# A change to a kernel

A Trainium2 kernel in raw Bass. Each change is traced through the code before it is run; then its result is given, and at the end why.

## The kernel

This version passes the check below. Parts that the changes do not touch are left out, as marked.

~~~python
from contextlib import ExitStack
import numpy as np
import concourse.bass as bass
from concourse import mybir
F32 = mybir.dt.float32
BF16 = mybir.dt.bfloat16
I32 = mybir.dt.int32
ALU = mybir.AluOpType
ACT = mybir.ActivationFunctionType
AX = mybir.AxisListType
P = 128
ROUND = 1.5 * 2.0 ** 23
# ... lines 13 to 19 stand in the diff
    S = S_PAD - P
    D = 32
    H = C // D
    G = H // 4
    INNER = wg_t.shape[1]
    NC = INNER // 512
    IK = INNER // P
# ... lines 27 to 31 left out
    PART = W_ELEMS // PARTS
# ... lines 33 to 38 stand in the diff
    with ExitStack() as ctx:
        def sb(name, shape, dt=F32):
            return ctx.enter_context(nc.sbuf_tensor(name, shape, dt))
        def sem(name):
            return ctx.enter_context(nc.semaphore(name))
        wq = sb("wq", [P, KT_N, C])
        wk = sb("wk", [P, KT_N, C])
        wv = sb("wv", [P, KT_N, C])
        wp = sb("wp", [P, KT_N, C])
# ... lines 48 to 55 stand in the diff
        abs_scratch = rows_t[:, :, :, :].rearrange("p r k t -> p (r k t)")[:, 0:ABS_PART // 2].bitcast(BF16)
        q_bd = sb("q_bd", [P, G, 4, T])
        q_bd_more = sb("q_bd_more", [P, G, 4, T])
        ctx_tile = sb("ctx_tile", [P, KT_N, P])
        ctx_more = sb("ctx_more", [P, KT_N, P])
        k_t = sb("k_t", [P, G, P])
# ... lines 62 to 68 stand in the diff
        h2_int = k_t_more[0:T, :, :].rearrange("p g s -> p (g s)")[:, 0:C // 2].bitcast(BF16)
# ... lines 70 to 72 left out
        bp_b = sb("bp_b", [T, C])
        ident = sb("ident", [P, P])
        ident_b = sb("ident_b", [P, P], BF16)
# ... lines 76 to 83 left out
        stat = sb("stat", [T, B, 6])
        mv = sb("mv", [T, B, 2])
# ... lines 86 to 88 left out
        mv2 = sb("mv2", [T, 2])
        veps2 = sb("veps2", [T, 1])
        rstd2 = sb("rstd2", [T, 1])
# ... lines 92 to 95 left out
        row_max = sb("row_max", [T, H])
        den = sb("den", [T, H])
        rden = sb("rden", [T, H])
# ... lines 99 to 120 stand in the diff
        m_count = probs_flat[:, 0:S]
# ... lines 122 to 136 stand in the diff
        BANK_T, BANK_DOWN = 6, 7
        REACH_BANKS = (6, 7)
        score_banks = ps[0:T, 0:4, :].rearrange("p b (h s) -> p (b h) s", s=P)
        y_banks = ps[0:T, Y0:Y0 + 2, 0:8 * DV].rearrange("p b (h d) -> p b h d", d=DV)
        ld_mask, ld_x0, ld_x1, ld_x, ld_bias = (
            sem(n) for n in ("ld_mask", "ld_x0", "ld_x1", "ld_x", "ld_bias"))
        ld_wq, ld_wk, ld_wv, ld_wp = (sem(n) for n in ("ld_wq", "ld_wk", "ld_wv", "ld_wp"))
        ld_ffw = [sem(f"ld_ffw{m}") for m in range(3)]
# ... lines 145 to 147 left out
        ln_chain, veps_ready, rstd_ready = sem("ln_chain"), sem("veps_ready"), sem("rstd_ready")
        xn_ready, xnt_mm, xnt_ready, xbp_ready = (sem(n) for n in ("xn_ready", "xnt_mm", "xnt_ready", "xbp_ready"))
        q_mm, q_ready, k_mm, k_ready, v_mm, v_ready = (
# ... lines 151 to 159 left out
        av_mm, den_ready, rden_ready, y_ready = (sem(n) for n in ("av_mm", "den_ready", "rden_ready", "y_ready"))
# ... lines 161 to 163 left out
        h2_ready, xabs_ready, xclip_ready, xrec_ready, xscale_ready, xround_ready, xint_ready, xq_ready = (
# ... lines 165 to 169 left out
        ld_more1, ld_mmore1, madd1, k1_mm, k1_ready, s1_mm, max1 = (
            sem(n) for n in ("ld_more1", "ld_mmore1", "madd1", "k1_mm", "k1_ready", "s1_mm", "max1"))
        ld_more2, ld_mmore2, madd2, k2_mm, k2_ready, v2_mm, v2_ready, s2_mm, sub2_first, sub2, exp2, pt2_mm, av2 = (
            sem(n) for n in ("ld_more2", "ld_mmore2", "madd2", "k2_mm", "k2_ready", "v2_mm", "v2_ready", "s2_mm",
                             "sub2_first", "sub2", "exp2", "pt2_mm", "av2"))
        xqt_mm, xqt_ready, gate_mm, up_mm, silu_ready, hid_ready = (
            sem(n) for n in ("xqt_mm", "xqt_ready", "gate_mm", "up_mm", "silu_ready", "hid_ready"))
        (cg_ready, habs4_ready, habs_ready, hclip_ready, hrec_ready, hscale_ready, hround_left, hround_right,
# ... lines 178 to 186 stand in the diff
            return eng.value_load(info[0:1, bass.ds(2 * B + i, 1)], min_val=0, max_val=(MAX_TILES - 1) * B)
# ... lines 188 to 194 stand in the diff
                first = sp.value_load(info[0:1, bass.ds(i, 1)], min_val=0, max_val=S)
                return first if isinstance(tile, int) else nc.s_assert_within(
                    first + P * tile, 0, S,
                    skip_runtime_bounds_check_because="a further tile starts before the last unmasked position")
            def load_tile(i, at, dst, row, done, row_done):
                src = ctx_t[bass.ds(i, 1), :, bass.ds(at, P)].rearrange("b (k p) s -> p (b k) s", p=P)
                sp.dma_start(dst, src).then_inc(done, 16)
                sp.dma_start(row, mask[bass.ds(i, 1), bass.ds(at, P)]).then_inc(row_done, 16)
            sp.wait_ge(start_ready, 1)
# ... lines 204 to 216 stand in the diff
                    with sp.Fori(0, more) as j:
                        at = tile_start(i, j + 1)
                        sp.wait_ge(more_used, before * 2 + (j + 1))
                        load_tile(i, at, ctx_more[:, :, :], mask_row_more, ld_more1, ld_mmore1)
                if not last:
                    at = tile_start(i + 1, 0)
# ... lines 223 to 228 stand in the diff
                        at = tile_start(i, j + 1)
# ... lines 230 to 236 stand in the diff
            sp.dma_start(ffw[1][:, :].rearrange("p (k n) -> p k n", k=KT_N),
                         wu_t.rearrange("(k p) n -> p k n", p=P)).then_inc(ld_ffw[1], 16)
            step(2)
            sp.dma_start(ffw[2][:, :].rearrange("p (k n) -> p k n", k=IK),
                         wd_t.rearrange("(k p) n -> p k n", p=P)).then_inc(ld_ffw[2], 16)
# ... lines 242 to 252 stand in the diff
            pool.iota(pos_up, pattern=[[1, S]], base=1, channel_multiplier=0).then_inc(consts, 1)
            pool.memset(ident[:, :], 0.0).then_inc(consts, 1)
            pool.memset(ident_b[:, :], 0.0).then_inc(consts, 1)
# ... lines 256 to 264 left out
            pool.wait_ge(veps_ready, 2)
# ... lines 266 to 278 stand in the diff
            def weight_scale(m):
                pool.wait_ge(asum_ready, m + 1)
                pool.partition_all_reduce(abs_all[:, m:m + 1], abs_sum[:, m:m + 1], P,
                                          bass.bass_isa.ReduceOp.add).then_inc(aall_ready, 1)
                pool.wait_ge(aall_ready, m + 1)
                pool.tensor_scalar(w_mean[:, m:m + 1], abs_all[:, m:m + 1], 1.0 / (P * W_ELEMS), 1e-5,
                                   ALU.mult, ALU.max).then_inc(wmean_ready, 1)
# ... lines 286 to 305 left out
        def _(pe):
# ... lines 307 to 313 left out
            def transposes(bank, src, mm):
                dst = ps[:, bank, 0:KT_N * T].rearrange("p (k t) -> p k t", k=KT_N)
# ... lines 316 to 334 left out
            def scores(queries, keys, madd, mm, groups=range(G)):
                for g in groups:
# ... lines 337 to 342 left out
                    if g % 2 and mm[g // 2] is not None:
                        last.then_inc(mm[g // 2], 1)
            def probs_transposes(half):
                for g in (2 * half, 2 * half + 1):
# ... lines 347 to 358 stand in the diff
                    with pe.Fori(0, more) as j:
                        pe.wait_ge(ld_more1, (before + j + 1) * 16)
                        pe.wait_ge(k_ready, i + 1)
                        project_k(ctx_more, k1_mm)
                        pe.wait_ge(k1_ready, before + j + 1)
                        pe.wait_ge(madd1, before + j + 1)
                        scores(q_bd, k_t_more, mask_add_more, (None, s1_mm))
                        pe.wait_ge(max1, before + j + 1)
                pe.wait_ge(k_ready, i + 1)
                pe.wait_ge(madd_ready, i + 1)
                scores(q_bd, k_t, mask_add, scores_mm, range(0, G // 2))
                if not last:
                    pe.wait_ge(v_ready, i + 1)
                    pe.wait_ge(xn_ready, i + 2)
                    transposes(J1, xn, xnt_mm)
                if not first:
                    pe.wait_ge(y_ready, i)
                    transposes(J0, y, yt_mm)
                scores(q_bd, k_t, mask_add, scores_mm, range(G // 2, G))
                if not first:
# ... lines 379 to 389 stand in the diff
                        pe.wait_ge(x1_ready, i)
                    pe.wait_ge(ld_ctx, (i + 2) * 16)
                    project_k(ctx_tile, k_mm)
# ... lines 393 to 413 stand in the diff
                        project_k(ctx_more, k2_mm)
                        project_v(ctx_more, v2_mm)
                        pe.wait_ge(k2_ready, before + j + 1)
                        pe.wait_ge(madd2, before + j + 1)
                        scores(q_bd_more, k_t_more, mask_add_more, (None, s2_mm))
                        pe.wait_ge(exp2, before + j + 1)
                        probs_transposes(0)
# ... lines 421 to 436 stand in the diff
            pe.wait_ge(consts, 9)
# ... lines 438 to 448 left out
            pe.wait_ge(ld_wv, 16)
# ... lines 450 to 457 stand in the diff
            back(B - 2, load_more(pe, B - 2))
            more = front(B - 1, last=True)
            back(B - 1, more, last=True)
# ... lines 461 to 532 stand in the diff
                act.wait_ge(mm, count)
                act.activation(dst[:, :, :], ps[:, bank, 0:KT_N * T].rearrange("p (k t) -> p k t", k=KT_N),
                               ACT.Copy).then_inc(done, 1)
# ... lines 536 to 544 left out
            def step(i, first=False, last=False):
                more = load_more(act, i)
                if not last:
                    evacuate_t(J1, xn_t, xnt_mm, i + 2, xnt_ready)
                if not first:
                    evacuate_t(J0, y_t, yt_mm, i, yt_ready)
                for half in range(2):
# ... lines 552 to 595 stand in the diff
                step(2 * m, first=(m == 0))
                weight_abs(m)
                step(2 * m + 1)
            step(B - 2)
            step(B - 1, last=True)
# ... lines 601 to 615 stand in the diff
            dve.memset(v_aug[:, :, D:DV], 1.0)
            dve.memset(v_aug_more[:, :, D:DV], 1.0).then_inc(more_used, 1)
# ... lines 618 to 622 left out
            def find_reach(k, pos):
# ... lines 624 to 638 stand in the diff
            dve.wait_ge(consts, 2)
            find_reach(0, pos_down)
            dve.wait_ge(ld_x0, 16)
# ... lines 642 to 660 left out
            def block_q():
                for q in range(4):
                    rows = slice(q * D, (q + 1) * D)
                    last = dve.tensor_tensor(q_bd[rows, :, q, :],
# ... lines 665 to 673 left out
            def subtract_max(half, done):
                heads = slice(8 * half, 8 * half + 8)
# ... lines 676 to 697 left out
            add_v_bias(v_aug, v_ready)
# ... lines 699 to 705 stand in the diff
                dve.wait_ge(st2_ready, b + 1)
                dve.bn_aggr(mv2[:, :], stat2[:, :]).then_inc(mv2_ready, 1)
# ... lines 708 to 716 stand in the diff
                    .then_inc(xabs_ready, 1)
                dve.wait_ge(xabs_ready, b + 1)
# ... lines 719 to 725 stand in the diff
                dve.tensor_scalar(h2[:, :], h2[:, :], xscale[:, 0:1], ROUND, ALU.mult, ALU.add)\
                    .then_inc(xround_ready, 1)
                dve.wait_ge(xround_ready, b + 1)
# ... lines 729 to 736 stand in the diff
            def ternary(m, parts):
                for part in range(parts[0], parts[-1] + 2):
                    if part in parts:
# ... lines 740 to 742 left out
                        dve.tensor_scalar(tern_tmp[:, part % 2, :], ffw[m][:, part * PART:(part + 1) * PART],
                                          ROUND, 1.0, ALU.subtract, ALU.min).then_inc(tint_ready, 1)
# ... lines 745 to 749 left out
            def step(i, first=False, last=False, matrix=None, matrix_rest=None):
                more = load_more(dve, i)
# ... lines 752 to 835 left out
                dve.reciprocal(rden[:, :], den[:, :]).then_inc(rden_ready, 1)
                dve.wait_ge(rden_ready, i + 1)
                dve.tensor_tensor(y[:, :].rearrange("p (b h d) -> p b h d", b=2, d=D), y_banks[:, :, :, 0:D],
                                  rden[:, :].rearrange("p (b h) -> p b h", b=2).unsqueeze(3)
                                  .to_broadcast([T, 2, 8, D]), ALU.mult).then_inc(y_ready, 1)
            step(0, first=True)
            for m in range(3):
# ... lines 843 to 911 stand in the diff
    from concourse.bass_utils import run_bass_kernel_spmd
# ... lines 913 to 916 left out
    context, mask = np.asarray(ctx_1024), np.asarray(mask_BxS2_ik0)
    B, S, C = context.shape
# ... lines 919 to 922 left out
    arrays = {
# ... lines 924 to 928 left out
        "wg_t": by_rows(L0_ffn_w_gate), "wu_t": by_rows(L0_ffn_w_up), "wd_t": by_rows(L0_ffn_w_down),
    }
# ... lines 931 to 937 stand in the diff
~~~

## The check

Each version is built for the chip and then run in the instruction-level simulator with its race detector on. The run must end, and the outputs must be finite and agree with the reference within bounds. A version can fail by a data race, a semaphore race, a deadlock, NaN or inf, wrong values, a read of memory that it has not written, or a refusal by the build. The simulator fills memory that was never written with NaN and refuses most reads of bytes that still belong to an earlier tile.

## Change 1, to the kernel above

~~~diff
--- before.py
+++ after.py
@@ -13,7 +13,7 @@
 MASKED = -1e30
 LEAST_MAX = -1e20
 EPS = 1e-5
-def xattn_ffn(nc, x, ctx_t, mask, wq_t, bq, wk_t, bk, wv_t, bv, wp_t, bp, wg_t, wu_t, wd_t, out):
+def xattn_ffn(nc, x, ctx_t, mask, wq_t, bq, wk_t, bk, wv_t, bv, wp_t, bp, wg_t, wu_t, wd_t, cut, out):
     B, T, C = x.shape
     KT_N = C // P
     S_PAD = ctx_t.shape[2]
@@ -33,6 +33,9 @@
     MAX_TILES = -(-S // P)
     SOFTMAX_SCALE = 1.0 / float(np.sqrt(np.float32(D)))
     DV = D + 1
+    ROWS = B * T
+    TILES = -(-ROWS // P)
+    LAST_ROWS = ROWS - (TILES - 1) * P
     SLOTS = 3
     PAIRS = (B - 2) // 2
     assert B == 2 * PAIRS + 2 and PAIRS == 3
@@ -48,8 +51,9 @@
         ffw = [sb(f"ffw{m}", [P, W_ELEMS]) for m in range(3)]
         tern = [w[:, 0:HALF].bitcast(BF16) for w in ffw]
         tern_tmp = sb("tern_tmp", [P, 2, PART], BF16)
-        x_all = sb("x_all", [T, B, C])
-        xq_all = sb("xq_all", [T, B, C], BF16)
+        x_all = sb("x_all", [P, B, C + 1])
+        xq = sb("xq", [T, C], BF16)
+        xq_t = sb("xq_t", [P, KT_N, ROWS], BF16)
         xn = sb("xn", [T, C])
         rows_t = sb("rows_t", [P, 2, KT_N, T])
         xn_t, y_t = rows_t[:, 0, :, :], rows_t[:, 1, :, :]
@@ -62,7 +66,8 @@
         k_t_more = sb("k_t_more", [P, G, P])
         v_aug = sb("v_aug", [P, H, DV])
         v_aug_more = sb("v_aug_more", [P, H, DV])
-        probs = sb("probs", [T, H, P])
+        probs_p = sb("probs", [P, H, P])
+        probs = probs_p[0:T, :, :]
         probs_t = sb("probs_t", [P, H, T])
         y = sb("y", [T, C])
         h2 = y
@@ -99,22 +104,21 @@
         xabs = sb("xabs", [T, 1])
         xrec = sb("xrec", [T, 1])
         xscale = sb("xscale", [T, 1])
-        dq = sb("dq", [T, B])
         abs_part = sb("abs_part", [P, 3, ABS_PARTS])
         abs_sum = sb("abs_sum", [P, 3])
         abs_all = sb("abs_all", [P, 3])
         w_mean = sb("w_mean", [P, 3])
         w_scale = sb("w_scale", [P, 3])
-        c_gate = sb("c_gate", [T, 1])
-        c_up = sb("c_up", [T, 1])
-        h_abs4 = sb("h_abs4", [T, NC])
-        h_abs = sb("h_abs", [T, 1])
-        h_clip = sb("h_clip", [T, 1])
+        c_gate = sb("c_gate", [P, 1])
+        c_up = sb("c_up", [P, 1])
+        h_abs4 = sb("h_abs4", [P, NC])
+        h_abs = sb("h_abs", [P, 1])
+        h_clip = sb("h_clip", [P, 1])
         x_clip = sb("x_clip", [T, 1])
         reach_d = sb("reach_d", [1, B])
-        h_rec = sb("h_rec", [T, 1])
-        h_scale = sb("h_scale", [T, 1])
-        c_down = sb("c_down", [T, B])
+        h_rec = sb("h_rec", [P, 1])
+        h_scale = sb("h_scale", [P, 1])
+        c_down = sb("c_down", [P, TILES])
         probs_flat = probs[0:B, :, :].rearrange("p h s -> p (h s)")
         m_int = probs_flat[:, 0:S].bitcast(I32)
         m_valid = probs_flat[:, S:2 * S]
@@ -122,15 +126,14 @@
         probs_t_flat = probs_t[0:B, :, :].rearrange("p h t -> p (h t)").bitcast(I32)
         pos_up = probs_t_flat[:, 0:S]
         pos_down = probs_t_flat[:, S:2 * S]
-        hid = probs[:, :, :].rearrange("p h s -> p (h s)")
+        hid = probs_p[:, :, :].rearrange("p h s -> p (h s)")
         wk_flat = wk[:, :, :].rearrange("p k c -> p (k c)")
-        hid_int = wk_flat[0:T, 0:INNER // 2].bitcast(BF16)
-        hid_q = wk_flat[0:T, INNER // 2:INNER].bitcast(BF16)
+        hid_int = wk_flat[:, 0:INNER // 2].bitcast(BF16)
+        hid_q = wk_flat[:, INNER // 2:INNER].bitcast(BF16)
         wq_flat = wq[:, :, :].rearrange("p k c -> p (k c)")
-        gate_act = wq_flat[0:T, 0:SLOTS * 512].rearrange("p (c n) -> p c n", c=SLOTS)
-        hid_t = q_bd[:, :, :, :].rearrange("p g q t -> p (g q t)")[:, 0:IK * T // 2].bitcast(BF16)\
+        gate_act = wq_flat[:, 0:SLOTS * 512].rearrange("p (c n) -> p c n", c=SLOTS)
+        hid_t = q_bd[:, :, :, :].rearrange("p g q t -> p (g q t)")[:, 0:IK * P // 2].bitcast(BF16)\
             .rearrange("p (k t) -> p k t", k=IK)
-        xq_t = xn_t[:, 0:2, :].rearrange("p k t -> p (k t)").bitcast(BF16).rearrange("p (k t) -> p k t", k=KT_N)
         ps = ctx.enter_context(nc.psum_tensor("ps", [P, 8, 512], F32))
         J0, J1, Y0 = 4, 5, 6
         BANKS_GATE, BANKS_UP = (4, 0, 2), (5, 1, 3)
@@ -178,9 +181,12 @@
          hint_ready, hq_ready) = (
             sem(n) for n in ("cg_ready", "habs4_ready", "habs_ready", "hclip_ready", "hrec_ready", "hscale_ready",
                              "hround_left", "hround_right", "hint_ready", "hq_ready"))
+        spilled, cut_ready = sem("spilled"), sem("cut_ready")
         ht_mm, ht_ready, down_mm, out_ready, stored = (
             sem(n) for n in ("ht_mm", "ht_ready", "down_mm", "out_ready", "stored"))
         block = ctx.enter_context(nc.Block())
+        def batch_rows(b):
+            return x_all[0:T, bass.ds(b, 1), 0:C].rearrange("t b c -> t (b c)")
         def load_more(eng, i):
             return eng.value_load(info[0:1, bass.ds(B + i, 1)], min_val=0, max_val=MAX_TILES - 1)
         def load_before(eng, i):
@@ -188,7 +194,7 @@
         @block.sync
         def _(sp):
             sp.dma_start(m_int, mask[:, 0:S]).then_inc(ld_mask, 16)
-            sp.dma_start(x_all[:, 0, :], x[0]).then_inc(ld_x0, 16)
+            sp.dma_start(x_all[0:T, 0, 0:C], x[0]).then_inc(ld_x0, 16)
             sp.dma_start(wq[:, :, :], wq_t.rearrange("(k p) o -> p k o", p=P)).then_inc(ld_wq, 16)
             sp.dma_start(wk[:, :, :], wk_t.rearrange("(k p) o -> p k o", p=P)).then_inc(ld_wk, 16)
             def tile_start(i, tile):
@@ -204,13 +210,25 @@
             load_tile(0, tile_start(0, 0), ctx_tile[:, :, :], mask_row[:, :], ld_ctx, ld_mrow)
             sp.dma_start(bq_c[:, :], bq).then_inc(ld_bias, 16)
             sp.dma_start(bk_c[:, :], bk).then_inc(ld_bias, 16)
-            sp.dma_start(x_all[:, 1, :], x[1]).then_inc(ld_x1, 16)
+            sp.dma_start(x_all[0:T, 1, 0:C], x[1]).then_inc(ld_x1, 16)
             sp.dma_start(bv_b[:, :], bv.partition_broadcast(P)).then_inc(ld_bias, 16)
             sp.dma_start(bp_b[:, :], bp.partition_broadcast(T)).then_inc(ld_bias, 16)
             sp.dma_start(wv[:, :, :], wv_t.rearrange("(k p) o -> p k o", p=P)).then_inc(ld_wv, 16)
-            sp.dma_start(x_all[:, 2:B, :], x[2:B].rearrange("b t c -> t b c")).then_inc(ld_x, 16)
+            sp.dma_start(x_all[0:T, 2:B, 0:C], x[2:B].rearrange("b t c -> t b c")).then_inc(ld_x, 16)
             sp.dma_start(wp[:, :, :], wp_t.rearrange("(k p) o -> p k o", p=P)).then_inc(ld_wp, 16)
-            def step(i, last=False):
+            def spill(b):
+                sp.wait_ge(xq_ready, b + 1)
+                sp.dma_start(cut[bass.ds(b * T, T), :], x_all[0:T, bass.ds(b, 1), :].rearrange("t b c -> t (b c)"))\
+                    .then_inc(spilled, 16)
+            def load_cut(t):
+                rows = LAST_ROWS if t == TILES - 1 else P
+                sp.wait_ge(spilled, 16 * ((t * P + rows - 1) // T + 1))
+                sp.dma_start(x_all[0:rows, t, :], cut[t * P:t * P + rows, :]).then_inc(cut_ready, 16)
+            def store(t):
+                rows = LAST_ROWS if t == TILES - 1 else P
+                sp.wait_ge(out_ready, t + 1)
+                sp.dma_start(out[t * P:t * P + rows, :], x_all[0:rows, t, 0:C]).then_inc(stored, 16)
+            def step(i, first=False, last=False):
                 more = load_more(sp, i)
                 with sp.If(more > 0):
                     before = load_before(sp, i)
@@ -223,6 +241,11 @@
                     sp.wait_ge(v_mm, i + 1)
                     sp.wait_ge(madd_ready, i + 1)
                     load_tile(i + 1, at, ctx_tile[:, :, :], mask_row[:, :], ld_ctx, ld_mrow)
+                else:
+                    for t in range(SLOTS):
+                        load_cut(t)
+                if not first:
+                    spill(i - 1)
                 with sp.If(more > 0):
                     before = load_before(sp, i)
                     with sp.Fori(0, more) as j:
@@ -230,7 +253,7 @@
                         sp.wait_ge(more_used, before * 2 + more + (j + 1))
                         load_tile(i, at, ctx_more[:, :, :], mask_row_more, ld_more2, ld_mmore2)
             sp.wait_ge(info_ready, 1)
-            step(0)
+            step(0, first=True)
             sp.dma_start(ffw[0][:, :].rearrange("p (k n) -> p k n", k=KT_N),
                          wg_t.rearrange("(k p) n -> p k n", p=P)).then_inc(ld_ffw[0], 16)
             step(1)
@@ -242,11 +265,15 @@
             with sp.Fori(3, B - 1) as i:
                 step(i)
             step(B - 1, last=True)
-            with sp.Fori(0, B) as b:
-                sp.wait_ge(out_ready, b + 1)
-                sp.dma_start(out[bass.ds(b, 1), :, :].rearrange("b t c -> t (b c)"),
-                             x_all[:, bass.ds(b, 1), :].rearrange("t b c -> t (b c)")).then_inc(stored, 16)
-            sp.wait_ge(stored, 16 * B)
+            store(0)
+            load_cut(3)
+            spill(B - 1)
+            store(1)
+            for t in range(4, TILES):
+                load_cut(t)
+            for t in range(2, TILES):
+                store(t)
+            sp.wait_ge(stored, 16 * TILES)
         @block.gpsimd
         def _(pool):
             pool.iota(pos_down, pattern=[[-1, S]], base=S, channel_multiplier=0).then_inc(consts, 1)
@@ -266,13 +293,12 @@
             pool.tensor_tensor(rstd[:, 1:2], veps[:, 1:2], minus_half[0:T, 1:2], ALU.pow).then_inc(rstd_ready, 1)
             pool.wait_ge(ld_bias, 64)
             pool.wait_ge(xn_ready, 1)
-            pool.tensor_tensor(x_all[:, 0, :], x_all[:, 0, :], bp_b[:, :], ALU.add).then_inc(xbp_ready, 1)
+            pool.tensor_tensor(batch_rows(0), batch_rows(0), bp_b[:, :], ALU.add).then_inc(xbp_ready, 1)
             pool.wait_ge(veps_ready, 3)
             pool.tensor_tensor(rstd[:, 2:B], veps[:, 2:B], minus_half[0:T, 2:B], ALU.pow).then_inc(rstd_ready, 1)
             def add_bias(i):
                 pool.wait_ge(xn_ready, i + 1)
-                row = x_all[:, bass.ds(i, 1), :].rearrange("t b c -> t (b c)")
-                pool.tensor_tensor(row, row, bp_b[:, :], ALU.add).then_inc(xbp_ready, 1)
+                pool.tensor_tensor(batch_rows(i), batch_rows(i), bp_b[:, :], ALU.add).then_inc(xbp_ready, 1)
             def inverse_deviation(i):
                 pool.wait_ge(veps2_ready, i + 1)
                 pool.tensor_tensor(rstd2[:, :], veps2[:, :], minus_half[0:T, 0:1], ALU.pow).then_inc(rstd2_ready, 1)
@@ -347,12 +373,12 @@
                     for q in range(4):
                         last = pe.transpose(ps[:, g, q * T:(q + 1) * T], probs[:, 4 * g + q, :], ident[0:T, 0:T])
                 return last
-            def weighted_sum(values, mm, first):
-                for h in range(H):
+            def weighted_sum(values, first, heads=range(H)):
+                for h in heads:
                     last = pe.matmul(ps[0:T, Y0 + h // 8, (h % 8) * DV:(h % 8 + 1) * DV], probs_t[:, h, :],
                                      values[:, h, :], start=(first and h % 8 == 0), stop=True, skip_group_check=True)
-                last.then_inc(mm, 1)
-            def front(i, first=False, last=False):
+                return last
+            def front(i, first=False, last=False, xq_before=True):
                 more = load_more(pe, i)
                 with pe.If(more > 0):
                     before = load_before(pe, i)
@@ -379,11 +405,7 @@
                     pe.wait_ge(ld_wp, 16)
                     pe.wait_ge(yt_ready, i)
                     project_out(J0)
-                if last:
-                    pe.wait_ge(v_ready, i + 1)
-                    pe.wait_ge(xq_ready, 1)
-                    xq_transposes(0, J1)
-                else:
+                if not last:
                     pe.wait_ge(xnt_ready, i + 2)
                     project_q(q_mm)
                     if not first:
@@ -393,21 +415,27 @@
                 for half in range(2):
                     pe.wait_ge(exp_ready[half], i + 1)
                     probs_transposes(half).then_inc(pt_mm[half], 1)
+                if xq_before:
+                    pe.wait_ge(xq_ready, i - 1)
+                    xq_transposes(BANK_T)
                 if not last:
                     pe.wait_ge(q_ready, i + 2)
                     project_v(ctx_tile, v_mm)
                 return more
-            def back(i, more, last=False):
+            def back(i, more, last=False, xq_before=True):
+                if xq_before:
+                    pe.wait_ge(xqt_ready, i - 1)
                 for half in range(2):
                     pe.wait_ge(pt_ready[half], i + 1)
-                weighted_sum(v_aug, av_mm, True)
+                    last_head = weighted_sum(v_aug, True, range(8 * half, 8 * half + 8))
+                last_head.then_inc(av_mm, 1)
                 with pe.If(more > 0):
                     before = load_before(pe, i)
                     with pe.Fori(0, more) as j:
                         pe.wait_ge(ld_more2, (before + j + 1) * 16)
                         if last:
                             pe.wait_ge(x1_ready, i)
-                            pe.wait_ge(xqt_ready, 1)
+                            pe.wait_ge(v_ready, i + 1)
                         else:
                             pe.wait_ge(k_ready, i + 2)
                             pe.wait_ge(v_ready, i + 2)
@@ -421,16 +449,15 @@
                         probs_transposes(1).then_inc(pt2_mm, 1)
                         pe.wait_ge(more_used, before * 2 + more + (j + 2))
                         pe.wait_ge(v2_ready, before + j + 1)
-                        weighted_sum(v_aug_more, av2, False)
+                        weighted_sum(v_aug_more, False).then_inc(av2, 1)
             def project_out(bank):
                 for k in range(KT_N):
                     last = pe.matmul(ps[0:T, bank, :], y_t[:, k, :], wp[:, k, :], start=(k == 0), stop=(k == KT_N - 1))
                 last.then_inc(z_mm, 1)
-            def xq_transposes(b, bank):
+            def xq_transposes(bank):
                 dst = ps[:, bank, 0:KT_N * T // 2].bitcast(BF16).rearrange("p (k t) -> p k t", k=KT_N)
                 for k in range(KT_N):
-                    last = pe.transpose(dst[:, k, :], xq_all[:, bass.ds(b, 1), k * P:(k + 1) * P]
-                                        .rearrange("t b c -> t (b c)"), ident_b[0:T, 0:T])
+                    last = pe.transpose(dst[:, k, :], xq[:, k * P:(k + 1) * P], ident_b[0:T, 0:T])
                 last.then_inc(xqt_mm, 1)
             pe.wait_ge(zeros, 1)
             warm_up(6)
@@ -450,8 +477,12 @@
             pe.wait_ge(q_ready, 1)
             project_v(ctx_tile, v_mm)
             pe.wait_ge(info_ready, 1)
-            front(0, first=True)
-            with pe.Fori(1, B - 1) as i:
+            front(0, first=True, xq_before=False)
+            back(0, load_more(pe, 0), xq_before=False)
+            front(1, xq_before=False)
+            back(1, load_more(pe, 1), xq_before=False)
+            front(2)
+            with pe.Fori(3, B - 1) as i:
                 more = load_more(pe, i - 1)
                 back(i - 1, more)
                 front(i)
@@ -461,72 +492,73 @@
             w_gate = tern[0].rearrange("p (k n) -> p k n", k=KT_N)
             w_up = tern[1].rearrange("p (k n) -> p k n", k=KT_N)
             w_down = tern[2].rearrange("p (k n) -> p k n", k=IK)
-            def gate_up(c):
+            def gate_up(t, c, rows=P):
                 for w, bank, mm in ((w_gate, BANKS_GATE[c % SLOTS], gate_mm), (w_up, BANKS_UP[c % SLOTS], up_mm)):
                     for k in range(KT_N):
-                        last = pe.matmul(ps[0:T, bank, :], xq_t[:, k, :], w[:, k, c * 512:(c + 1) * 512],
-                                         start=(k == 0), stop=(k == KT_N - 1))
+                        last = pe.matmul(ps[0:rows, bank, :], xq_t[:, k, bass.ds(t * P, rows)],
+                                         w[:, k, c * 512:(c + 1) * 512], start=(k == 0), stop=(k == KT_N - 1))
                     last.then_inc(mm, 1)
-            def hid_transposes(half):
-                dst = ps[:, BANK_T, 0:8 * T // 2].bitcast(BF16).rearrange("p (k t) -> p k t", k=8)
+            def hid_transposes(half, rows=P):
+                dst = ps[:, BANK_T, :].bitcast(BF16).rearrange("p (k t) -> p k t", k=8)
                 for k in range(8):
-                    last = pe.transpose(dst[:, k, :], hid_q[:, (8 * half + k) * P:(8 * half + k + 1) * P],
-                                        ident_b[0:T, 0:T])
+                    last = pe.transpose(dst[:, k, 0:rows], hid_q[0:rows, (8 * half + k) * P:(8 * half + k + 1) * P],
+                                        ident_b[0:rows, 0:rows])
                 last.then_inc(ht_mm, 1)
-            def down(slices):
+            def down(slices, rows=P):
                 for k in slices:
-                    last = pe.matmul(ps[0:T, BANK_DOWN, :], hid_t[:, k, :], w_down[:, k, :],
+                    last = pe.matmul(ps[0:rows, BANK_DOWN, :], hid_t[:, k, 0:rows], w_down[:, k, :],
                                      start=(k == 0), stop=(k == IK - 1))
                 return last
-            def step2(b, last=False):
-                pe.wait_ge(xqt_ready, b + 1)
-                pe.wait_ge(hid_ready, b * NC)
+            def step2(t, rows=P, xq_last=False):
+                pe.wait_ge(hid_ready, t * NC)
                 for c in range(SLOTS):
-                    gate_up(c)
-                pe.wait_ge(hq_ready, b * 2 - 1)
+                    gate_up(t, c, rows)
+                pe.wait_ge(hq_ready, t * 2 - 1)
                 hid_transposes(0)
-                pe.wait_ge(hid_ready, b * NC + 1)
-                gate_up(3)
-                pe.wait_ge(hq_ready, b * 2)
-                pe.wait_ge(ht_ready, b * 2 - 1)
+                pe.wait_ge(hid_ready, t * NC + 1)
+                gate_up(t, 3, rows)
+                pe.wait_ge(hq_ready, t * 2)
+                pe.wait_ge(ht_ready, t * 2 - 1)
                 hid_transposes(1)
                 down(range(0, IK // 2))
-                pe.wait_ge(ht_ready, b * 2)
-                if last:
-                    down(range(IK // 2, IK)).then_inc(down_mm, 1)
-                else:
-                    down(range(IK // 2, 3 * IK // 4))
-                    pe.wait_ge(xq_ready, b + 2)
-                    xq_transposes(b + 1, BANK_T)
-                    down(range(3 * IK // 4, IK)).then_inc(down_mm, 1)
+                pe.wait_ge(ht_ready, t * 2)
+                if xq_last:
+                    pe.wait_ge(xq_ready, B)
+                    xq_transposes(BANK_T)
+                down(range(IK // 2, IK)).then_inc(down_mm, 1)
+                if xq_last:
+                    pe.wait_ge(xqt_ready, B)
             pe.wait_ge(tern_ready, 2 * PARTS)
+            pe.wait_ge(v_ready, B)
             pe.wait_ge(x1_ready, B - 1)
-            pe.wait_ge(xqt_ready, 1)
-            gate_up(0)
+            gate_up(0, 0)
             pe.wait_ge(y_ready, B)
             transposes(BANK_T, y, yt_mm)
-            gate_up(1)
+            gate_up(0, 1)
             pe.wait_ge(yt_ready, B)
             project_out(BANK_DOWN)
-            gate_up(2)
+            pe.wait_ge(xq_ready, B - 1)
+            xq_transposes(BANK_T)
+            gate_up(0, 2)
             pe.wait_ge(hid_ready, 1)
-            gate_up(3)
-            pe.wait_ge(xq_ready, 2)
-            xq_transposes(1, BANK_T)
+            gate_up(0, 3)
             pe.wait_ge(tern_ready, 3 * PARTS)
+            pe.wait_ge(xqt_ready, B - 1)
             pe.wait_ge(x1_ready, B)
-            with pe.Fori(1, B - 1) as b:
-                step2(b)
-            step2(B - 1, last=True)
-            pe.wait_ge(hq_ready, B * 2 - 1)
-            hid_transposes(0)
-            pe.wait_ge(hq_ready, B * 2)
-            pe.wait_ge(ht_ready, B * 2 - 1)
-            hid_transposes(1)
-            pe.wait_ge(out_ready, B - 1)
-            down(range(0, IK // 2))
-            pe.wait_ge(ht_ready, B * 2)
-            down(range(IK // 2, IK)).then_inc(down_mm, 1)
+            step2(1)
+            step2(2, xq_last=True)
+            with pe.Fori(3, TILES - 1) as t:
+                step2(t)
+            step2(TILES - 1, rows=LAST_ROWS)
+            pe.wait_ge(hq_ready, TILES * 2 - 1)
+            hid_transposes(0, LAST_ROWS)
+            pe.wait_ge(hq_ready, TILES * 2)
+            pe.wait_ge(ht_ready, TILES * 2 - 1)
+            hid_transposes(1, LAST_ROWS)
+            pe.wait_ge(out_ready, TILES - 1)
+            down(range(0, IK // 2), LAST_ROWS)
+            pe.wait_ge(ht_ready, TILES * 2)
+            down(range(IK // 2, IK), LAST_ROWS).then_inc(down_mm, 1)
         @block.scalar
         def _(act):
             def evacuate_t(bank, dst, mm, count, done):
@@ -552,44 +584,44 @@
                     act.wait_ge(sub_ready[half], i + 1)
                     part = probs[:, 8 * half:8 * half + 8, :]
                     act.activation(part, part, ACT.Exp, scale=SOFTMAX_SCALE).then_inc(exp_ready[half], 1)
-                if last:
-                    evacuate_xq(0, J1)
                 for half in range(2):
                     act.wait_ge(pt_mm[half], i + 1)
                     src = ps[:, 2 * half:2 * half + 2, 0:4 * T].rearrange("p b (h t) -> p b h t", t=T)
                     dst = probs_t[:, 8 * half:8 * half + 8, :].rearrange("p (b h) t -> p b h t", b=2)
                     act.activation(dst, src, ACT.Copy).then_inc(pt_ready[half], 1)
+                if i > 1:
+                    evacuate_xq(i - 2)
                 with act.If(more > 0):
                     before = load_before(act, i)
                     with act.Fori(0, more) as j:
                         act.wait_ge(sub2, before + j + 1)
                         act.activation(probs[:, :, :], probs[:, :, :], ACT.Exp, scale=SOFTMAX_SCALE).then_inc(exp2, 1)
-            def evacuate_xq(b, bank):
+            def evacuate_xq(b):
                 act.wait_ge(xqt_mm, b + 1)
-                act.activation(xq_t, ps[:, bank, 0:KT_N * T // 2].bitcast(BF16)
+                act.activation(xq_t[:, :, b * T:(b + 1) * T], ps[:, BANK_T, 0:KT_N * T // 2].bitcast(BF16)
                                .rearrange("p (k t) -> p k t", k=KT_N), ACT.Copy).then_inc(xqt_ready, 1)
-            def silu(b, c):
-                act.wait_ge(gate_mm, b * NC + (c + 1))
-                act.activation(gate_act[:, c % SLOTS, :], ps[0:T, BANKS_GATE[c % SLOTS], :], ACT.Silu,
-                               scale=c_gate[:, 0:1]).then_inc(silu_ready, 1)
-            def evacuate_hid(b, half):
-                act.wait_ge(ht_mm, b * 2 + (half + 1))
-                act.activation(hid_t[:, 8 * half:8 * half + 8, :], ps[:, BANK_T, 0:8 * T // 2].bitcast(BF16)
-                               .rearrange("p (k t) -> p k t", k=8), ACT.Copy).then_inc(ht_ready, 1)
-            def scale_and_round(b):
-                act.wait_ge(hscale_ready, b + 1)
-                right = hid[:, INNER // 2:INNER]
-                act.activation(right, right, ACT.Copy, bias=ROUND, scale=h_scale[:, 0:1]).then_inc(hround_right, 1)
-            def step2(b, last=False):
-                act.wait_ge(cg_ready, b + 1)
+            def silu(t, c, rows=P):
+                act.wait_ge(gate_mm, t * NC + (c + 1))
+                act.activation(gate_act[0:rows, c % SLOTS, :], ps[0:rows, BANKS_GATE[c % SLOTS], :], ACT.Silu,
+                               scale=c_gate[0:rows, 0:1]).then_inc(silu_ready, 1)
+            def evacuate_hid(t, half, rows=P):
+                act.wait_ge(ht_mm, t * 2 + (half + 1))
+                act.activation(hid_t[:, 8 * half:8 * half + 8, 0:rows], ps[:, BANK_T, :].bitcast(BF16)
+                               .rearrange("p (k t) -> p k t", k=8)[:, :, 0:rows], ACT.Copy).then_inc(ht_ready, 1)
+            def scale_and_round(t, rows=P):
+                act.wait_ge(hscale_ready, t + 1)
+                right = hid[0:rows, INNER // 2:INNER]
+                act.activation(right, right, ACT.Copy, bias=ROUND, scale=h_scale[0:rows, 0:1]).then_inc(hround_right, 1)
+            def step2(t, rows=P, xq_last=False):
+                act.wait_ge(cg_ready, t + 1)
                 for c in range(SLOTS):
-                    silu(b, c)
-                evacuate_hid(b - 1, 0)
-                silu(b, 3)
-                evacuate_hid(b - 1, 1)
-                if not last:
-                    evacuate_xq(b + 1, BANK_T)
-                scale_and_round(b)
+                    silu(t, c, rows)
+                evacuate_hid(t - 1, 0)
+                silu(t, 3, rows)
+                evacuate_hid(t - 1, 1)
+                if xq_last:
+                    evacuate_xq(B - 1)
+                scale_and_round(t, rows)
             evacuate_t(J1, xn_t, xnt_mm, 1, xnt_ready)
             act.wait_ge(info_ready, 1)
             for m in range(3):
@@ -601,15 +633,18 @@
             act.wait_ge(cg_ready, 1)
             silu(0, 0)
             evacuate_t(BANK_T, y_t, yt_mm, B, yt_ready)
-            for c in range(1, NC):
-                silu(0, c)
-            evacuate_xq(1, BANK_T)
+            silu(0, 1)
+            evacuate_xq(B - 2)
+            silu(0, 2)
+            silu(0, 3)
             scale_and_round(0)
-            with act.Fori(1, B - 1) as b:
-                step2(b)
-            step2(B - 1, last=True)
-            evacuate_hid(B - 1, 0)
-            evacuate_hid(B - 1, 1)
+            step2(1)
+            step2(2, xq_last=True)
+            with act.Fori(3, TILES - 1) as t:
+                step2(t)
+            step2(TILES - 1, LAST_ROWS)
+            evacuate_hid(TILES - 1, 0, LAST_ROWS)
+            evacuate_hid(TILES - 1, 1, LAST_ROWS)
         @block.vector
         def _(dve):
             dve.memset(q_bd[:, :, :, :], 0.0).then_inc(zeros, 1)
@@ -624,15 +659,14 @@
                 link(dve.tensor_tensor(m_count, m_valid, pos, ALU.mult))
                 dve.tensor_reduce(reach[:, k:k + 1], m_count, AX.X, ALU.max).then_inc(reach_ready, 1)
             def stats(b):
-                dve.bn_stats(stat[:, b, :], x_all[:, b, :]).then_inc(ln_chain, 1)
+                dve.bn_stats(stat[:, b, :], batch_rows(b)).then_inc(ln_chain, 1)
                 dve.wait_ge(ln_chain, 2 * b + 1)
                 dve.bn_aggr(mv[:, b, :], stat[:, b, :]).then_inc(ln_chain, 1)
             def variances(first, end):
                 dve.wait_ge(ln_chain, 2 * end)
                 dve.tensor_scalar(veps[:, first:end], mv[:, first:end, 1], EPS, None, ALU.add).then_inc(veps_ready, 1)
             def normalise(b):
-                row = x_all[:, bass.ds(b, 1), :].rearrange("t b c -> t (b c)")
-                dve.tensor_scalar(xn[:, :], row, mv[:, bass.ds(b, 1), 0:1].rearrange("t b k -> t (b k)"),
+                dve.tensor_scalar(xn[:, :], batch_rows(b), mv[:, bass.ds(b, 1), 0:1].rearrange("t b k -> t (b k)"),
                                   rstd[:, bass.ds(b, 1)], ALU.subtract, ALU.mult).then_inc(xn_ready, 1)
             dve.wait_ge(ld_mask, 16)
             link(dve.tensor_scalar(m_valid, m_int, 0.0, None, ALU.not_equal))
@@ -699,7 +733,7 @@
             def residual_and_stats(b, bank=J0):
                 dve.wait_ge(z_mm, b + 1)
                 dve.wait_ge(xbp_ready, b + 1)
-                row = x_all[:, bass.ds(b, 1), :].rearrange("t b c -> t (b c)")
+                row = batch_rows(b)
                 dve.tensor_tensor(row, ps[0:T, bank, :], row, ALU.add).then_inc(x1_ready, 1)
                 dve.wait_ge(x1_ready, b + 1)
                 dve.bn_stats(stat2[:, :], row).then_inc(st2_ready, 1)
@@ -708,9 +742,8 @@
                 dve.wait_ge(mv2_ready, b + 1)
                 dve.tensor_scalar(veps2[:, :], mv2[:, 1:2], EPS, None, ALU.add).then_inc(veps2_ready, 1)
             def quantise_x(b):
-                row = x_all[:, bass.ds(b, 1), :].rearrange("t b c -> t (b c)")
                 dve.wait_ge(rstd2_ready, b + 1)
-                dve.tensor_scalar(h2[:, :], row, mv2[:, 0:1], rstd2[:, 0:1], ALU.subtract, ALU.mult)\
+                dve.tensor_scalar(h2[:, :], batch_rows(b), mv2[:, 0:1], rstd2[:, 0:1], ALU.subtract, ALU.mult)\
                     .then_inc(h2_ready, 1)
                 dve.wait_ge(h2_ready, b + 1)
                 dve.tensor_reduce(xabs[:, :], h2[:, :], AX.X, ALU.max, apply_absolute_value=True)\
@@ -719,7 +752,7 @@
                 dve.tensor_scalar(x_clip[:, :], xabs[:, :], 1e-5, None, ALU.max).then_inc(xclip_ready, 1)
                 dve.wait_ge(xclip_ready, b + 1)
                 dve.reciprocal(xrec[:, :], x_clip[:, :]).then_inc(xrec_ready, 1)
-                dve.tensor_scalar(dq[:, bass.ds(b, 1)], x_clip[:, :], 1.0 / 127.0, None, ALU.mult)
+                dve.tensor_scalar(x_all[0:T, b, C:C + 1], x_clip[:, :], 1.0 / 127.0, None, ALU.mult)
                 dve.wait_ge(xrec_ready, b + 1)
                 dve.tensor_scalar(xscale[:, :], xrec[:, :], 127.0, None, ALU.mult).then_inc(xscale_ready, 1)
                 dve.wait_ge(xscale_ready, b + 1)
@@ -729,8 +762,9 @@
                 dve.tensor_scalar(h2_int, h2[:, :], ROUND, 127.0, ALU.subtract, ALU.min)\
                     .then_inc(xint_ready, 1)
                 dve.wait_ge(xint_ready, b + 1)
-                dve.tensor_scalar(xq_all[:, bass.ds(b, 1), :].rearrange("t b c -> t (b c)"), h2_int, -128.0,
-                                  None, ALU.max).then_inc(xq_ready, 1)
+                if b:
+                    dve.wait_ge(xqt_mm, b)
+                dve.tensor_scalar(xq[:, :], h2_int, -128.0, None, ALU.max).then_inc(xq_ready, 1)
             def weight_sum(m):
                 dve.wait_ge(abs_ready, ABS_PARTS * (m + 1))
                 dve.tensor_reduce(abs_sum[:, m:m + 1], abs_part[:, m, :], AX.X, ALU.add).then_inc(asum_ready, 1)
@@ -843,69 +877,74 @@
                 step(2 * m + 1, matrix=m)
                 step(2 * m + 2, matrix_rest=m)
             step(B - 1, last=True)
-            def scales(b):
-                dve.tensor_tensor(c_gate[:, :], dq[:, bass.ds(b, 1)], w_mean[0:T, 0:1], ALU.mult)
-                dve.tensor_tensor(c_up[:, :], dq[:, bass.ds(b, 1)], w_mean[0:T, 1:2], ALU.mult).then_inc(cg_ready, 1)
-            def product(b, c):
-                dve.wait_ge(up_mm, b * NC + (c + 1))
-                dve.wait_ge(silu_ready, b * NC + (c + 1))
-                dve.scalar_tensor_tensor(hid[:, c * 512:(c + 1) * 512], ps[0:T, BANKS_UP[c % SLOTS], :], c_up[:, 0:1],
-                                         gate_act[:, c % SLOTS, :], ALU.mult, ALU.mult).then_inc(hid_ready, 1)
-            def largest(b, c):
-                dve.wait_ge(hid_ready, b * NC + (c + 1))
-                dve.tensor_reduce(h_abs4[:, c:c + 1], hid[:, c * 512:(c + 1) * 512], AX.X, ALU.max,
+            def scales(t, rows=P):
+                dve.wait_ge(cut_ready, (t + 1) * 16)
+                dq = x_all[0:rows, bass.ds(t, 1), C:C + 1].rearrange("t b c -> t (b c)")
+                dve.tensor_tensor(c_gate[0:rows, :], dq, w_mean[0:rows, 0:1], ALU.mult)
+                dve.tensor_tensor(c_up[0:rows, :], dq, w_mean[0:rows, 1:2], ALU.mult).then_inc(cg_ready, 1)
+            def product(t, c, rows):
+                dve.wait_ge(up_mm, t * NC + (c + 1))
+                dve.wait_ge(silu_ready, t * NC + (c + 1))
+                dve.scalar_tensor_tensor(hid[0:rows, c * 512:(c + 1) * 512], ps[0:rows, BANKS_UP[c % SLOTS], :],
+                                         c_up[0:rows, 0:1], gate_act[0:rows, c % SLOTS, :], ALU.mult, ALU.mult)\
+                    .then_inc(hid_ready, 1)
+            def largest(t, c, rows):
+                dve.wait_ge(hid_ready, t * NC + (c + 1))
+                dve.tensor_reduce(h_abs4[0:rows, c:c + 1], hid[0:rows, c * 512:(c + 1) * 512], AX.X, ALU.max,
                                   apply_absolute_value=True).then_inc(habs4_ready, 1)
-            def largest_of_all(b):
-                dve.wait_ge(habs4_ready, b * NC + NC)
-                dve.tensor_reduce(h_abs[:, :], h_abs4[:, :], AX.X, ALU.max).then_inc(habs_ready, 1)
-            def quantise_hidden(b, first=False):
-                dve.wait_ge(habs_ready, b + 1)
-                dve.tensor_scalar(h_clip[:, :], h_abs[:, :], 1e-5, None, ALU.max).then_inc(hclip_ready, 1)
-                dve.wait_ge(hclip_ready, b + 1)
-                dve.reciprocal(h_rec[:, :], h_clip[:, :]).then_inc(hrec_ready, 1)
-                dve.tensor_scalar(c_down[:, bass.ds(b, 1)], h_clip[:, :], 1.0 / 127.0, w_mean[0:T, 2:3],
+            def largest_of_all(t, rows):
+                dve.wait_ge(habs4_ready, t * NC + NC)
+                dve.tensor_reduce(h_abs[0:rows, :], h_abs4[0:rows, :], AX.X, ALU.max).then_inc(habs_ready, 1)
+            def quantise_hidden(t, rows, first):
+                dve.wait_ge(habs_ready, t + 1)
+                dve.tensor_scalar(h_clip[0:rows, :], h_abs[0:rows, :], 1e-5, None, ALU.max).then_inc(hclip_ready, 1)
+                dve.wait_ge(hclip_ready, t + 1)
+                dve.reciprocal(h_rec[0:rows, :], h_clip[0:rows, :]).then_inc(hrec_ready, 1)
+                dve.tensor_scalar(c_down[0:rows, bass.ds(t, 1)], h_clip[0:rows, :], 1.0 / 127.0, w_mean[0:rows, 2:3],
                                   ALU.mult, ALU.mult)
-                dve.wait_ge(hrec_ready, b + 1)
-                dve.tensor_scalar(h_scale[:, :], h_rec[:, :], 127.0, None, ALU.mult).then_inc(hscale_ready, 1)
-                dve.wait_ge(hscale_ready, b + 1)
+                dve.wait_ge(hrec_ready, t + 1)
+                dve.tensor_scalar(h_scale[0:rows, :], h_rec[0:rows, :], 127.0, None, ALU.mult).then_inc(hscale_ready, 1)
+                dve.wait_ge(hscale_ready, t + 1)
                 left, right = slice(0, INNER // 2), slice(INNER // 2, INNER)
-                dve.tensor_scalar(hid[:, left], hid[:, left], h_scale[:, 0:1], ROUND, ALU.mult, ALU.add)\
-                    .then_inc(hround_left, 1)
+                dve.tensor_scalar(hid[0:rows, left], hid[0:rows, left], h_scale[0:rows, 0:1], ROUND,
+                                  ALU.mult, ALU.add).then_inc(hround_left, 1)
                 for half, cols, rounded in ((0, left, hround_left), (1, right, hround_right)):
-                    dve.wait_ge(rounded, b + 1)
-                    dve.tensor_scalar(hid_int[:, cols], hid[:, cols], ROUND, 127.0, ALU.subtract, ALU.min)\
+                    dve.wait_ge(rounded, t + 1)
+                    dve.tensor_scalar(hid_int[0:rows, cols], hid[0:rows, cols], ROUND, 127.0, ALU.subtract, ALU.min)\
                         .then_inc(hint_ready, 1)
-                    dve.wait_ge(hint_ready, b * 2 + (half + 1))
+                    dve.wait_ge(hint_ready, t * 2 + (half + 1))
                     if not first:
-                        dve.wait_ge(ht_mm, b * 2 + (half - 1))
-                    dve.tensor_scalar(hid_q[:, cols], hid_int[:, cols], -128.0, None, ALU.max).then_inc(hq_ready, 1)
-            def output(b):
-                dve.wait_ge(down_mm, b + 1)
-                row = x_all[:, bass.ds(b, 1), :].rearrange("t b c -> t (b c)")
-                dve.scalar_tensor_tensor(row, ps[0:T, BANK_DOWN, :], c_down[:, bass.ds(b, 1)], row,
+                        dve.wait_ge(ht_mm, t * 2 + (half - 1))
+                    dve.tensor_scalar(hid_q[0:rows, cols], hid_int[0:rows, cols], -128.0, None, ALU.max)\
+                        .then_inc(hq_ready, 1)
+            def output(t, rows=P):
+                dve.wait_ge(down_mm, t + 1)
+                row = x_all[0:rows, bass.ds(t, 1), 0:C].rearrange("t b c -> t (b c)")
+                dve.scalar_tensor_tensor(row, ps[0:rows, BANK_DOWN, :], c_down[0:rows, bass.ds(t, 1)], row,
                                          ALU.mult, ALU.add).then_inc(out_ready, 1)
-            def step2(b, first=False, last=False):
+            def step2(t, rows=P, next_rows=P, first=False):
                 for c in range(NC):
-                    product(b, c)
+                    product(t, c, rows)
                     if c:
-                        largest(b, c - 1)
+                        largest(t, c - 1, rows)
                     if first and c == 1:
                         residual_and_stats(B - 1, BANK_DOWN)
-                largest(b, NC - 1)
-                largest_of_all(b)
-                if not last:
-                    scales(b + 1)
-                quantise_hidden(b, first)
+                largest(t, NC - 1, rows)
+                largest_of_all(t, rows)
+                if next_rows:
+                    scales(t + 1, next_rows)
+                quantise_hidden(t, rows, first)
                 if not first:
-                    output(b - 1)
+                    output(t - 1)
             scales(0)
             step2(0, first=True)
             step2(1)
             quantise_x(B - 1)
-            with dve.Fori(2, B - 1) as b:
-                step2(b)
-            step2(B - 1, last=True)
-            output(B - 1)
+            with dve.Fori(2, TILES - 2) as t:
+                step2(t)
+            step2(TILES - 2, next_rows=LAST_ROWS)
+            step2(TILES - 1, rows=LAST_ROWS, next_rows=0)
+            output(TILES - 1, LAST_ROWS)
 def kernel(x, ctx_1024, mask_BxS2_ik0, L0_xattn_Wq, L0_xattn_bq, L0_xattn_Wk, L0_xattn_bk, L0_xattn_Wv, L0_xattn_bv,
            L0_xattn_Wp, L0_xattn_bp, L0_ffn_w_gate, L0_ffn_w_up, L0_ffn_w_down):
     import concourse.bacc as bacc
@@ -931,7 +970,9 @@
     nc = bacc.Bacc("TRN2", target_bir_lowering=False, num_devices=1)
     args = {n: nc.dram_tensor(f"in_{n}", a.shape, mybir.dt.from_np(a.dtype), kind="ExternalInput").ap()
             for n, a in arrays.items()}
-    out = nc.dram_tensor("out", arrays["x"].shape, F32, kind="ExternalOutput").ap()
-    xattn_ffn(nc, *args.values(), out)
+    batches, rows, dim = arrays["x"].shape
+    out = nc.dram_tensor("out", (batches * rows, dim), F32, kind="ExternalOutput").ap()
+    cut = nc.dram_tensor("cut", (batches * rows, dim + 1), F32, kind="Internal").ap()
+    xattn_ffn(nc, *args.values(), cut, out)
     result = run_bass_kernel_spmd(nc, [{f"in_{n}": a for n, a in arrays.items()}], core_ids=[0])
-    return result.results[0]["out"]
+    return result.results[0]["out"].reshape(batches, rows, dim)
~~~

### Trace

1. Hunks in order.
 - Signature: new DRAM operand `cut`. Constants ROWS, TILES, LAST_ROWS.
 - SBUF: `x_all` becomes [P, B, C+1]; `xq_all` becomes a one-batch `xq`; `xq_t` gets its own tile; `probs_p` gets 128 partitions; `dq` goes; FFN scalars get P rows; `c_down` is [P, TILES]; the hid and gate views widen.
 - Semaphores: `spilled`, `cut_ready`. Helper `batch_rows`.
 - SP: x loads into `0:C`; `spill`, `load_cut`, `store`; the last step and tail are rewritten.
 - Pool: `batch_rows` only.
 - PE: xq transposes move into `front` on BANK_T; `back` splits the weighted sum; FFN loops run over tiles.
 - ACT: `evacuate_xq` into `xq_t`; row-limited FFN.
 - DVE: dequantiser goes to column C of `x_all`; `xq` reuse wait; tiled FFN.
 - Host: flat `out`, Internal `cut`, a reshape.

2. Sizes. PAIRS == 3 gives B = 8. `ps[0:T, bank, :]` against `wp` gives C = 512, so KT_N = 4, H = 16, G = 4. The hid view gives INNER = 2048, NC = 4, IK = 16. T is not printed. `hid_t` takes IK*P/2 = 1024 words from a row of 16T, so T must be at least 64. SBUF growth: x_all +32 bytes, xq_all −8192, xq +1024, xq_t +64T, small scalars aside. At T = 100 the net is about −740 bytes, so space is no issue.

3. PE bank 6 is both Y0 and BANK_T. Does `xq_transposes(BANK_T)` in `front(i)` overwrite y sums still being read? `pe.wait_ge(y_ready, i)` precedes it in the same front, after DVE has read both banks. Does `back(i)` write bank 6 while ACT reads it? `pe.wait_ge(xqt_ready, i - 1)` closes that. The later weighted sum uses start at h = 0 and h = 8, so each bank's bits are cleared again.

4. The counts. front(2) waits xq_ready 1 and transposes batch 0; front(7) waits 6 and transposes batch 5. The tail waits xq_ready 7 for batch 6, and step2(2) waits 8 for batch 7. That is eight `xqt_mm`. ACT evacuates batches 0 to 5 in steps 2 to 7, then B-2 and B-1. These agree.

5. `quantise_x(b)` waits `xqt_mm, b`. Can this stall step i? Batch i-2 is transposed in front(i), after exp_ready, which needs DVE's subtraction. The position of quantise_x inside DVE's step is in omitted lines. Its operand h2 is `y` and it needs z_mm from front(i), so a place after the subtractions is consistent; a deadlock cannot be shown from the print.

6. The last front lost `wait_ge(v_ready, i + 1)`. Does `weighted_sum(v_aug, True, ...)` in back(7) read too early? For other steps PE waits v_ready i+1 before the second half of the scores, so DVE must add the v bias before subtracting half 1. front(7) still waits exp_ready[1] at 8, which follows that subtraction. The exact line for the last step is omitted, but the chain covers it. Bank J1 is guarded before gate_up by `pe.wait_ge(v_ready, B)`.

7. FFN tail. PE step2(t) writes BANK_DOWN after `hid_ready, t*NC + 1`, which follows DVE's output(t-2). Step2(2) waits xq_ready 8; DVE reaches quantise_x(7) after step2(1), whose output(0) needs only tile 0's down product. Bank 6: `ht_ready, 4` precedes the xq transposes there, and `xqt_ready, B` follows them. No cycle.
 DVE trips: 0, 1, 2..TILES-3, TILES-2, TILES-1. PE trips: 1, 2, 3..TILES-2, TILES-1. These match. Transposes and matmuls with LAST_ROWS start at partition 0.

8. SP order. `load_cut(0..2)` sits in step 7 before spill(6); spills 0 to 5 have been issued. Tile 2 needs 383//T + 1 of them, at most 6 for T at or above 64. store(0) waits out_ready 1; DVE's step2(1) needs cut_ready 48, already issued. load_cut(3) follows, before DVE's scales(3). Later loads follow store(1). No deadlock at, for instance, T = 100 (TILES = 7).

9. Does column C reach DRAM correctly? DVE writes it before the instruction that raises xq_ready, and spill waits xq_ready b+1. Its source is one contiguous [T, 513] row set. It is written before it is read.

10. Does the wait on `spilled` name particular DMAs? Each spill does `.then_inc(spilled, 16)`; no step waits on `spilled` before step 7. So six DMAs share one semaphore. With T = 100, load_cut(0) waits 16*(127//100 + 1) = 32, while up to 96 have been issued. Increments of spills 2 to 5 can help fill 32, as far as the waits on `spilled` tell. The Trainium skill on DMA says exactly this: two DMAs in flight on one semaphore can fill each other's count, and completion is not FIFO per issuing engine.
 The long steps between spills separate them in time, but no wait on `spilled` orders them.

11. `cut_ready` is tighter. load_cut(0), (1), (2) are issued one after another, each `.then_inc(cut_ready, 16)`; the waits between them are on `spilled`, normally long met. DVE `scales(0)` waits `cut_ready, 16`, then reads `x_all[0:128, 0, 512]`. Sixteen can be made of increments from loads 0, 1 and 2 together. scales(1) waits 32 with 48 issued. Nothing makes SP or DVE observe load 0 before load 1 starts. Does any other wait close it? `scales` contains only this one, and PE's waits concern xq_t, not x_all. It stays open.

12. The printed old waits show another habit: separate `ld_x0`, `ld_x1`, `ld_x`, one semaphore per ffw load, `ld_more1` gated by `more_used`, and `stored` awaited only at its full total. Whether the omitted `ld_bias` users wait at a partial count is not printed. The Trainium skill does not say whether the detector credits one queue's order; on the chip that order is not given.

13. Forecast: the arithmetic, banks and trip counts hold. The fault met first is the partial wait on a semaphore shared by DMAs in flight, at `load_cut(0)` on `spilled` and at `scales(0)` on `cut_ready`. A semaphore race is the expected failure; a pass remains possible if same-queue DMA increments are taken as ordered.

Verdict before the run: it fails with a semaphore race (chance of passing: 42 in 100).

### Result

The version failed with a semaphore race.

~~~text
SemaphoreRace: SP (I-729) waits for semaphore $214 spilled >= 32, which can be met by SP (I-281) (incremented it to 16), SP (I-416) (incremented it to 32) and also by SP (I-600) (incremented it to 80), SP (I-600) (incremented it to 96): on hardware the wait may pass after either.
~~~

## Trying a fix

Step 10 found it: I-729 is load_cut's wait for 32 on `spilled`; I-281 and I-416 are the counted spills, I-600 the looped one reaching 80 and 96. Each spill must follow the previous completion. Step 11's `cut_ready` needs the same ordering between loads.

~~~diff
--- before.py
+++ after.py
@@ -218,4 +218,6 @@
             sp.dma_start(wp[:, :, :], wp_t.rearrange("(k p) o -> p k o", p=P)).then_inc(ld_wp, 16)
             def spill(b):
+                if not isinstance(b, int) or b:
+                    sp.wait_ge(spilled, b * 16)
                 sp.wait_ge(xq_ready, b + 1)
                 sp.dma_start(cut[bass.ds(b * T, T), :], x_all[0:T, bass.ds(b, 1), :].rearrange("t b c -> t (b c)"))\
@@ -223,4 +225,6 @@
             def load_cut(t):
                 rows = LAST_ROWS if t == TILES - 1 else P
+                if t:
+                    sp.wait_ge(cut_ready, 16 * t)
                 sp.wait_ge(spilled, 16 * ((t * P + rows - 1) // T + 1))
                 sp.dma_start(x_all[0:rows, t, :], cut[t * P:t * P + rows, :]).then_inc(cut_ready, 16)
~~~

Spill b starts only at 16*b, and load t only at 16*t, so every uncounted increment follows the counted ones. This also covers load_cut(4) beside spill(7). Both new waits count only DMAs already issued, so they add no cycle. No space or count changes. The remaining risk is a second fault hidden by the first, in left-out lines or in reuse of x_all, xq or the banks. Chance of passing: 83 in 100.

The patched version passed the check.

The pass confirms that with both added waits no race on `spilled` or `cut_ready` is reported; it was not run on a chip. The patch cures the fault: completions on each semaphore now come one by one. It gives up the overlap of spills with one another and of loads with one another. The try's "must" is stricter than the rule: for the wait for 32, spill 1 need not follow spill 0, and a semaphore for each transfer in flight would also do. No run tested the `cut_ready` hunk alone, so its need rests on the code. No further place to mend shows in the printed lines.

## Why change 1 failed

The deciding rule comes from the message and the Trainium skill on DMA: a partial count on a semaphore shared by DMAs in flight does not show which of them have landed. With `wait_ge`, an increment that the wait did not count is safe when it is ordered after the wait or after the counted increments.

Before the change there was no `cut`. DVE took the dequantiser from `dq` in SBUF, and `stored` was awaited only at its full total.

A chip could be harmed at `cut_ready`: engines finish independently, so `scales(0)` could read column C of `x_all` before load 0 has landed. No run on a chip tested it.

The trace in hindsight. The forecast was right. Step 10 decided it, and its sentence "Increments of spills 2 to 5 can help fill 32" agrees with the message. The result settles step 12's doubt: the order of one issuing queue was not credited here. Step 11's second fault stands by the same rule, though the failing run reported only the first; the patched version orders those loads as well. Steps 5 and 6 rested partly on left-out lines. T was never printed. The wait for 32 fits any T from 64 to 127, but `load_cut(3)` comes before `spill(B - 1)`, when seven spills have been issued, and waits for 16 * (511 // T + 1). Since the patched version ended, that is at most 112, so T is at least 74.

To carry over. When a change lets several DMAs increment one semaphore, compare each wait with the total that may have been issued before the wait passes: unless earlier completions were awaited in between, only the full total shows that particular transfers have landed.
